# A change to a kernel

A Trainium2 kernel in raw Bass. Each change is traced through the code before it is run; then its result is given, and at the end why.

## The inputs

From the reference program:

~~~python
kernel_name = 'mk_decoder_preln_d2_seqx_r8_9af73f'
~~~

The reference program's inputs, by name, type and shape:

~~~text
x: float32 [64, 64, 128]
ctx_768: float32 [64, 64, 96]
L0_attn_W_in: float32 [512, 128]
L0_attn_conv_w: float32 [256, 1, 4]
L0_attn_conv_b: float32 [256]
L0_attn_W_x: float32 [40, 256]
L0_attn_W_dt: float32 [256, 8]
L0_attn_b_dt: float32 [256]
L0_attn_A_log: float32 [256, 16]
L0_attn_D: float32 [256]
L0_attn_W_out: float32 [128, 256]
L0_xattn_Wq: float32 [128, 128]
L0_xattn_bq: float32 [128]
L0_xattn_Wk: float32 [96, 128]
L0_xattn_bk: float32 [128]
L0_xattn_Wv: float32 [96, 128]
L0_xattn_bv: float32 [128]
L0_xattn_Wo: float32 [128, 128]
L0_xattn_bo: float32 [128]
L0_ffn_Wg: float32 [128, 8]
L0_ffn_W1: float32 [8, 128, 512]
L0_ffn_b1: float32 [8, 512]
L0_ffn_W2: float32 [8, 512, 128]
L0_ffn_b2: float32 [8, 128]
L1_attn_in_proj_weight: float32 [384, 128]
L1_attn_in_proj_bias: float32 [384]
L1_attn_out_proj_weight: float32 [128, 128]
L1_attn_out_proj_bias: float32 [128]
L1_xattn_Wq: float32 [128, 128]
L1_xattn_bq: float32 [128]
L1_xattn_Wk: float32 [96, 128]
L1_xattn_bk: float32 [128]
L1_xattn_Wv: float32 [96, 128]
L1_xattn_bv: float32 [128]
L1_xattn_Wo: float32 [128, 128]
L1_xattn_bo: float32 [128]
L1_ffn_router_w: float32 [8, 128]
L1_ffn_gate_w: float32 [8, 128, 256]
L1_ffn_gate_b: float32 [8, 256]
L1_ffn_up_w: float32 [8, 128, 256]
L1_ffn_up_b: float32 [8, 256]
L1_ffn_down_w: float32 [8, 256, 128]
L1_ffn_down_b: float32 [8, 128]
~~~

## The kernel

This version passes the check below. Parts that the changes do not touch are left out, as marked.

~~~python
import numpy as np
from contextlib import ExitStack
import concourse.bass as bass
from concourse import mybir
BATCH, SEQ, D, DC = 64, 64, 128, 96
TOKENS = BATCH * SEQ
P = 128
GROUP = 512
TILES = GROUP // P
GROUPS = TOKENS // GROUP
EXPERTS = 8
HEADS, HD = 16, 8
LN_EPS = 1e-5
# ... lines 14 to 19 left out
class Count:
    def __init__(self, sem, base=0):
        self.sem, self.base, self.n = sem, base, 0
    def at(self, n):
# ... lines 24 to 28 left out
def linker(eng, count):
    def link(ins):
        count(ins)
        eng.wait_ge(count.sem, count.at(count.n))
        return ins
    return link
def bc(ap, axis, n):
    ap = ap.unsqueeze(axis)
    shape = list(ap.shape)
    shape[axis] = n
# ... lines 39 to 41 left out
class Memory:
    def __init__(self, nc, ctx, prefix):
        self.nc, self.ctx, self.prefix = nc, ctx, prefix
        self.sems = []
    def sb(self, name, shape, dt=F32):
        return self.ctx.enter_context(self.nc.sbuf_tensor(f"{self.prefix}_{name}", shape, dt))
    def ps(self, name, shape):
        return self.ctx.enter_context(self.nc.psum_tensor(f"{self.prefix}_{name}", shape, F32))
    def sem(self, name):
        self.sems.append(self.nc.alloc_semaphore(name=f"{self.prefix}_{name}"))
        return self.sems[-1]
    def clear(self):
        self.nc.clear_and_free_semaphores(self.sems)
        self.nc.all_engine_barrier()
class LayerNorm:
    LINKS = 3
    def __init__(self, m, tiles=TILES):
        self.stats = m.sb("stats", [P, tiles, 6])
        self.sum = m.sb("ln_sum", [P, tiles])
        self.mean = m.sb("ln_mean", [P, tiles])
        self.diff = m.sb("ln_diff", [P, tiles])
        self.m2 = m.sb("ln_m2", [P, tiles])
        self.dm2 = m.sb("ln_dm2", [P, tiles])
        self.var_eps = m.sb("ln_var_eps", [P, tiles])
        self.rstd = m.sb("ln_rstd", [P, tiles])
        self.minus_half = m.sb("ln_minus_half", [P, tiles])
def layer_norm_stats(v, link, x, ln):
    for t in range(TILES):
        ins = v.bn_stats(ln.stats[:, t, :], x[:, t, :])
    link(ins)
    layer_norm_moments(v, link, ln)
def layer_norm_moments(v, link, ln):
    v.tensor_tensor(ln.sum[:, :], ln.stats[:, :, 1], ln.stats[:, :, 4], ALU.add)
    v.tensor_tensor(ln.diff[:, :], ln.stats[:, :, 1], ln.stats[:, :, 4], ALU.subtract)
    link(v.tensor_tensor(ln.m2[:, :], ln.stats[:, :, 2], ln.stats[:, :, 5], ALU.add))
# ... lines 77 to 82 stand in the diff
                              ALU.subtract, ALU.mult)
    return ins
def reach(eng, sem, value):
    if not (isinstance(value, int) and value <= 0):
        eng.wait_ge(sem, value)
def everything(t):
# ... lines 89 to 95 stand in the diff
    EXP_AND_LN = "natural_log_exp_and_others"
    PAD = TAPS - 1
    SEQS = GROUP // SEQ
# ... lines 99 to 103 left out
    HALF = GROUP // 2
    with ExitStack() as ctx:
        m = Memory(nc, ctx, pre)
        ctx.callback(m.clear)
        ident = m.sb("ident", [P, P])
# ... lines 109 to 117 left out
        ln = LayerNorm(m, LANES)
# ... lines 119 to 139 left out
        rows_bc = nc.dram_tensor(f"{pre}_rows_bc", (2, 2 * N, GROUP), F32).ap()
        pA = m.ps("pA", [P, DECAYS, SEQS, SEQ])
        pT = m.ps("pT", [P, 2, 2, 2 * P])
        pY = m.ps("pY", [P, 2, HALF])
        pM = m.ps("pM", [P, 2, GROUP])
# ... lines 145 to 150 stand in the diff
        xd_psum, low_ready, c_psum, c_ready = m.sem("xd_psum"), m.sem("low_ready"), m.sem("c_psum"), m.sem("c_ready")
        bc_ready, bc_out = m.sem("bc_ready"), m.sem("bc_out")
        b_in = [m.sem(f"b_in{i}") for i in range(CHUNKS)]
# ... lines 154 to 159 left out
        y_ready, o_psum, o_done = m.sem("y_ready"), m.sem("o_psum"), m.sem("o_done")
        block = ctx.enter_context(nc.Block())
        NW = 7
        def xg(g):
            return x[:, g * TILES:(g + 1) * TILES, :]
        def lanes(part):
            return slice((0, TILES, 2 * TILES)[part], (TILES, 2 * TILES, LANES)[part])
        def bank(name, g):
            first = {"xT": pM[:, 0, :], "x0": pM[:, 1, :], "x1": pT[:, 0, :, :].rearrange("p a b -> p (a b)"),
# ... lines 169 to 173 left out
            if g == 0 and name in first:
                return first[name]
# ... lines 176 to 179 left out
        def _(sp):
            def load(g, n, sem):
                sp.dma_start(x[:, g * TILES:(g + n) * TILES, :],
                             src.rearrange("(n p) d -> p n d", p=P)[:, g * TILES:(g + n) * TILES, :]
                             ).then_inc(sem, 16)
            load(0, 1, x_first)
            sp.dma_start(conv_w, w[pre + "_conv_w"].rearrange("a b c -> (a b c)").partition_broadcast(P)
                         ).then_inc(taps_in, 16)
            sp.dma_start(everything(w_in_t), w[f"{pre}_w_in_t"]).then_inc(taps_in, 16)
            sp.dma_start(everything(ident), w["ident"]).then_inc(ident_in, 16)
            for buf, name in ((conv_b, "conv_b"), (a_neg, "a_log"), (w_x, "w_x"), (w_dt, "w_dt"), (b_dt, "b_dt"),
                              (d_skip, "d_skip"), (w_out_t, "w_out_t")):
                sp.dma_start(everything(buf), w[f"{pre}_{name}"]).then_inc(w_in, 16)
            load(1, GROUPS - 1, x_rest)
# ... lines 194 to 197 left out
            def load_b(g, i):
                reach(sp, dbx_ready, (g - 1) * N + (i + 1) * PER)
                sp.dma_start(b_sb[:, i * PER:(i + 1) * PER, :],
                             rows_bc[g % 2, i * PER:(i + 1) * PER, :].partition_broadcast(P)).then_inc(b_in[i], 16)
            sp.wait_ge(x_first, 16)
            sp.wait_ge(x_rest, 16)
            for g in range(GROUPS):
# ... lines 205 to 210 stand in the diff
            pool.memset(xnT[:, :, 0:PAD], 0.0).then_inc(consts, 1)
            pool.memset(zeros[:, :], 0.0).then_inc(consts, 1)
            pool.wait_ge(consts, 3)
            def rstd(part):
                at = lanes(part)
                pool.wait_ge(var_ready, part + 1)
                pool.tensor_tensor(ln.rstd[:, at], ln.var_eps[:, at], ln.minus_half[:, at],
                                   ALU.pow).then_inc(rstd_ready, 1)
            def normalised(g):
                pool.wait_ge(rstd_ready, 3)
                pool.wait_ge(xT_psum, g)
                for t in range(TILES):
                    n = g * TILES + t
                    ins = pool.tensor_scalar(xn[:, t, :], xg(g)[:, t, :], ln.mean[:, n:n + 1], ln.rstd[:, n:n + 1],
                                             ALU.subtract, ALU.mult)
                ins.then_inc(xn_ready, 1)
            def soft_fix(g):
                pool.wait_ge(ln_ready, g + 1)
                pool.wait_ge(err_ready, g + 1)
                pool.tensor_tensor(lnv[:, :, :], lnv[:, :, :], e1[:, :, :], ALU.subtract).then_inc(fix_ready, 1)
# ... lines 231 to 249 left out
            rstd(0)
            rstd(1)
            rstd(2)
            pool.wait_ge(b_in[0], 16)
            pool.wait_ge(dbx_ready, 1)
            for k in range(K):
# ... lines 256 to 261 left out
                    gate(c - 1)
                if n == 13 and c + 1 < GROUPS:
                    soft_fix(c + 1)
# ... lines 265 to 270 stand in the diff
            v.wait_ge(consts, 3)
            v.wait_ge(x_first, 16)
            link = linker(v, Count(chain, 0))
            def layer_norm(part):
                if part == 1:
                    v.wait_ge(x_rest, 16)
                at = lanes(part)
                for n in range(at.start, at.stop):
                    ins = v.bn_stats(ln.stats[:, n, :], x[:, n, :])
                link(ins)
                mean_a, mean_b = ln.stats[:, at, 1], ln.stats[:, at, 4]
                v.tensor_tensor(ln.sum[:, at], mean_a, mean_b, ALU.add)
                v.tensor_tensor(ln.diff[:, at], mean_a, mean_b, ALU.subtract)
                link(v.tensor_tensor(ln.m2[:, at], ln.stats[:, at, 2], ln.stats[:, at, 5], ALU.add))
                v.tensor_scalar(ln.mean[:, at], ln.sum[:, at], 0.5, None, ALU.mult)
                v.tensor_scalar(ln.m2[:, at], ln.m2[:, at], 1.0 / D, LN_EPS, ALU.mult, ALU.add)
                link(v.scalar_tensor_tensor(ln.dm2[:, at], ln.diff[:, at], 0.25, ln.diff[:, at], ALU.mult, ALU.mult))
                v.tensor_tensor(ln.var_eps[:, at], ln.m2[:, at], ln.dm2[:, at], ALU.add).then_inc(var_ready, 1)
# ... lines 289 to 295 left out
            def first_products():
                v.wait_ge(ln_ready, 1)
                v.wait_ge(err_ready, 1)
                v.tensor_tensor(lnv[:, :, :], lnv[:, :, :], e1[:, :, :], ALU.subtract).then_inc(fix_ready, 1)
# ... lines 300 to 306 left out
            def normalised(g):
                reach(v, xT_psum, g)
                v.wait_ge(rstd_ready, g + 1)
# ... lines 310 to 315 left out
            def rounding_of_1p(g):
                v.wait_ge(soft_link, 2 * g + 2)
                v.scalar_tensor_tensor(e1[:, :, :], e1p[:, :, :], -1.0, e1[:, :, :], ALU.add,
                                       ALU.subtract).then_inc(err_ready, 1)
# ... lines 320 to 363 left out
            def residual(g):
                v.wait_ge(o_psum, g + 1)
                v.tensor_tensor(xg(g), bank("out", g).rearrange("p (t d) -> p t d", d=D), xg(g),
                                ALU.add).then_inc(o_done, 1)
# ... lines 368 to 373 left out
            v.tensor_scalar(a_neg[:, :, :], a_neg[:, :, :], -1.0, None, ALU.mult).then_inc(setup, 1)
# ... lines 375 to 377 left out
            v.wait_ge(w_in, 16 * NW)
# ... lines 379 to 387 left out
            for k in range(K + 1):
# ... lines 389 to 400 left out
                if c + 1 < GROUPS:
                    if n == 8:
                        rounding_of_1p(c + 1)
                    if n == 12:
# ... lines 405 to 410 stand in the diff
            act.preload_act_table_set(EXP_AND_LN)
            act.wait_ge(consts, 3)
# ... lines 413 to 481 left out
            act.wait_ge(w_in, 16 * NW)
# ... lines 483 to 493 left out
            for k in range(K + 2):
                c, n = k // N, k % N
                if k < K:
                    if n == 0:
                        act.wait_ge(dt_ready, c + 1)
                    if k == 0:
                        act.wait_ge(setup, 1)
# ... lines 501 to 530 left out
        def _(pe):
# ... lines 532 to 633 left out
            def project_out(g, tiles):
                if tiles[0] == 0:
                    pe.wait_ge(y_ready, g + 1)
                    pe.wait_ge(z_ready, 2 * min(g + 3, GROUPS))
                    if g + 2 >= GROUPS:
                        pe.wait_ge(o_done, g)
# ... lines 640 to 649 left out
            pe.wait_ge(w_in, 16 * NW)
# ... lines 651 to 713 left out
def sparse_ffn_phase(nc, pre, w, src, dst, gated):
# ... lines 715 to 721 left out
    LANES = GROUPS * TILES
    slots = nc.dram_tensor(f"{pre}_slots", (E * CAP + BLOCK, ROW), F32).ap()
    answers = nc.dram_tensor(f"{pre}_answers", (2 * TOKENS, D), F32).ap()
    with ExitStack() as ctx:
        m = Memory(nc, ctx, pre)
        ctx.callback(m.clear)
        ident = m.sb("ident", [P, P])
# ... lines 729 to 737 left out
        stats = m.sb("stats", [P, LANES, 6])
        ln_sum, mean, diff, m2, dm2, var_eps, rstd, minus_half = (
# ... lines 740 to 748 left out
        both = m.sb("both", [P, 2, TILES, E], BF16)
# ... lines 750 to 752 left out
        at = m.sb("at", [P, 2, TILES, E])
# ... lines 754 to 763 left out
        before = m.sb("before", [1, BLOCKS])
# ... lines 765 to 776 left out
        bank = m.ps("bank", [P, 8, GROUP])
        T0, L0, R0 = 0, 2, 4
        H0, Y0, X0 = 0, 4, 6
        consts_in, x_first, x_rest = m.sem("consts_in"), m.sem("x_first"), m.sem("x_rest")
        consts, bf_ready, ids_done = m.sem("consts"), m.sem("bf_ready"), m.sem("ids_done")
        var_ready, rstd_ready, xn_ready = m.sem("var_ready"), m.sem("rstd_ready"), m.sem("xn_ready")
# ... lines 783 to 798 left out
        NW = 7
# ... lines 800 to 802 left out
        def _(sp):
            def load(g, n, sem):
                sp.dma_start(x[:, g * TILES:(g + n) * TILES, :],
                             src.rearrange("(n p) d -> p n d", p=P)[:, g * TILES:(g + n) * TILES, :]
                             ).then_inc(sem, 16)
            load(0, 1, x_first)
            for buf, name in ((ident, "ident"), (wr, pre + "_wr"), (rev, "rev"), (tri, "tri"), (region, "region"),
                              (ids, "ids"), (plan, "plan")):
                sp.dma_start(everything(buf), w[name]).then_inc(consts_in, 16)
# ... lines 812 to 849 left out
        def _(pool):
            pool.memset(minus_half[:, :], -0.5).then_inc(consts, 1)
            pool.memset(pad[:, :, 0:D], 0.0).then_inc(consts, 1)
            pool.memset(pad[:, :, D:ROW].bitcast(I32), 2 * TOKENS).then_inc(consts, 1)
# ... lines 854 to 857 left out
            for part, (lo, hi) in enumerate(((0, TILES), (TILES, LANES))):
                pool.wait_ge(var_ready, part + 1)
                pool.tensor_tensor(rstd[:, lo:hi], var_eps[:, lo:hi], minus_half[:, lo:hi],
                                   ALU.pow).then_inc(rstd_ready, 1)
            pool.wait_ge(consts_in, 16 * NW)
# ... lines 863 to 883 left out
        def _(v):
            link = linker(v, Count(chain, 0))
            def layer_norm(lo, hi):
# ... lines 887 to 895 left out
                v.tensor_tensor(var_eps[:, lo:hi], m2[:, lo:hi], dm2[:, lo:hi], ALU.add).then_inc(var_ready, 1)
            def normal(g):
                v.wait_ge(rstd_ready, 1 if g == 0 else 2)
# ... lines 899 to 937 left out
            v.wait_ge(consts_in, 16 * NW)
# ... lines 939 to 1013 left out
        def _(act):
# ... lines 1015 to 1025 left out
            def copy_bT(j):
                act.wait_ge(bT_psum, j + 1)
                reach(act, h_psum, 2 * (j - 1))
                act.activation(xT[:, j % 2, :], bank[:, X0 + j % 2, 0:BLOCK], ACT.Identity).then_inc(bT_ready, 1)
# ... lines 1030 to 1048 left out
        def _(pe):
            pe.wait_ge(consts_in, 16 * NW)
# ... lines 1051 to 1126 left out
class Stage:
# ... lines 1128 to 1131 left out
COLS = HD + 1
HALF = P // 2
LANES = GROUPS * TILES
O_END = 2 * HEADS * COLS
# ... lines 1136 to 1163 stand in the diff
    kT = m.sb("kT", [P, 2, 4, GROUP])
    vd = m.sb("vd", [P, 2, 2 * TILES, HEADS // 2, 2, COLS])
    smax = m.sb("smax", [P, 4, 8])
# ... lines 1167 to 1172 left out
    if guarded:
        nan_sum = m.sb("nan_sum", [P, GROUP])
        nan_col = m.sb("nan_col", [P, 4])
# ... lines 1176 to 1182 stand in the diff
        alt_dram = nc.dram_tensor(f"{pre}_alt_all", (BATCH, D), F32).ap()
        st.alt = alt
        lim_done, s_neg, nan_added, k_sum = m.sem("lim_done"), m.sem("s_neg"), m.sem("nan_added"), m.sem("k_sum")
# ... lines 1186 to 1189 left out
    pS, pPT, pO, pM = bank[:, 0:4, :], bank[:, 4, :], bank[:, 5, :], bank[:, 6:8, :]
    w_in = m.sem("w_in")
    kv_first, kv_rest = m.sem("kv_first"), m.sem("kv_rest")
    consts, setup, bias_psum, bias_ready = m.sem("consts"), m.sem("setup"), m.sem("bias_psum"), m.sem("bias_ready")
    var_ready, rstd_ready, xn_ready = m.sem("var_ready"), m.sem("rstd_ready"), m.sem("xn_ready")
    xT_psum, xnT_ready = m.sem("xT_psum"), m.sem("xnT_ready")
    k_psum, k_ready, q_psum, q_ready = m.sem("k_psum"), m.sem("k_ready"), m.sem("q_psum"), m.sem("q_ready")
    v_psum, v_ready, xb_ready = m.sem("v_psum"), m.sem("v_ready"), m.sem("xb_ready")
    s_psum, max_done, s_used = m.sem("s_psum"), m.sem("max_done"), m.sem("s_used")
    exp_done, pt_psum, pt_ready = m.sem("exp_done"), m.sem("pt_psum"), m.sem("pt_ready")
    pv_psum, o_used, rden_done = m.sem("pv_psum"), m.sem("o_used"), m.sem("rden_done")
    ot_psum, ot_ready, y_psum, y_done = m.sem("ot_psum"), m.sem("ot_ready"), m.sem("y_psum"), m.sem("y_done")
# ... lines 1202 to 1209 stand in the diff
    st.xg = xg
    def sync_loads(sp):
        for buf, name in names[0::2]:
            sp.dma_start(everything(buf), w[name]).then_inc(w_in, 16)
        if not self_attn:
            sp.dma_start(kv[:, 0:GROUP], ctxT[:, 0:GROUP]).then_inc(kv_first, 16)
            sp.dma_start(kv[:, GROUP:TOKENS], ctxT[:, GROUP:TOKENS]).then_inc(kv_rest, 16)
    st.sync_loads = sync_loads
    def rstd(pool, g):
        pool.wait_ge(var_ready, g + 1)
        pool.tensor_tensor(ln.rstd[:, :], ln.var_eps[:, :], ln.minus_half[:, :], ALU.pow).then_inc(rstd_ready, 1)
    def normal(v, g):
        reach(v, xT_psum, g)
        v.wait_ge(rstd_ready, g + 1)
        layer_norm_apply(v, xg(g), ln, xn).then_inc(xn_ready, 1)
    def sync_other_rows(sp):
# ... lines 1226 to 1228 left out
        for half in range(2):
            sp.dma_start(alt[half * HALF:(half + 1) * HALF, :, :],
                         alt_dram.rearrange("(n b) d -> b n d", b=2)[half].partition_broadcast(HALF)
# ... lines 1232 to 1248 stand in the diff
            pool.wait_ge(q_ready, g + 1)
            reach(pool, nan_added, g)
            pool.tensor_tensor(nan_sum[:, :], nan_sum[:, :], qT[:, g, :], ALU.add).then_inc(nan_added, 1)
        pool.wait_ge(bias_ready, 1)
    st.pool_sum_q = pool_sum_q
    def pool_start(pool):
        pool.memset(ln.minus_half[:, :], -0.5).then_inc(consts, 1)
        pool.memset(everything(vd), 0.0).then_inc(consts, 1)
        for hl in range(2):
            pool.wait_ge(consts, 2 + hl)
            pool.memset(vd[hl * HALF:(hl + 1) * HALF, :, :, :, hl, HD:COLS], 1.0).then_inc(consts, 1)
        pool.wait_ge(consts, 4)
        rstd(pool, 0)
        rstd(pool, 1)
        pool.wait_ge(bias_ready, 1)
    st.pool_start = pool_start
    def pool_add_bias(pool, g):
        pool.wait_ge(xn_ready, g + 1)
        if guarded:
# ... lines 1268 to 1272 left out
    st.pool_add_bias, st.pool_rstd, st.normal = pool_add_bias, rstd, normal
# ... lines 1274 to 1277 left out
    def less_max(v, n):
# ... lines 1279 to 1281 left out
        if guarded:
            v.wait_ge(lim_done, n + 1)
            v.scalar_tensor_tensor(out, s, -CLAMP, bc(smax[:, n % 4, :], 2, SEQ), ALU.max,
                                   ALU.subtract).then_inc(s_used, 1)
        else:
            v.wait_ge(max_done, n + 1)
            v.tensor_tensor(out, s, bc(smax[:, n % 4, :], 2, SEQ), ALU.subtract).then_inc(s_used, 1)
# ... lines 1289 to 1300 left out
    def residual(v, g, link=None):
        v.wait_ge(xb_ready, g + 1)
        v.wait_ge(y_psum, g + 1)
        ins = v.tensor_tensor(xg(g), pM[:, 1, :].rearrange("p (t d) -> p t d", d=D), xg(g), ALU.add)
        if guarded:
# ... lines 1306 to 1312 left out
    def layer_norm(v, link, g):
        layer_norm_stats(v, link, xg(g), ln)
        v.tensor_tensor(ln.var_eps[:, :], ln.m2[:, :], ln.dm2[:, :], ALU.add).then_inc(var_ready, 1)
    st.layer_norm = layer_norm
    def vector_start(v, link, x_wait):
# ... lines 1318 to 1321 left out
        v.wait_ge(w_in, 16 * NW)
        v.tensor_scalar(bq_scaled[:, :], bq[:, :], SCALE, None, ALU.mult)
        v.tensor_copy(bv_cols[:, :], bc(bv_col[:, 0], 1, P))
        v.tensor_scalar(bk_masked[:, :], mask[:, :], bk[:, 0:1], None, ALU.mult).then_inc(setup, 1)
# ... lines 1326 to 1328 left out
        normal(v, 1)
        v.wait_ge(bias_psum, 1)
# ... lines 1331 to 1357 stand in the diff
        v.tensor_tensor(bias[:, :], pO[:, 0:D], bo[:, :], ALU.add).then_inc(bias_ready, 1)
    st.vector_start_guarded = vector_start_guarded
    def vector_guard(v, link, i):
        if i == 0:
            v.wait_ge(v_sum, 1)
            v.tensor_scalar(v_mean[:, :], pO[:, P:P + BATCH], bv_col[:, 0:1], None, ALU.add).then_inc(v_mean_ready, 1)
        if i == 1:
            v.wait_ge(alt_psum, 1)
            v.tensor_tensor(alt_rows[:, :], pO[0:BATCH, 2 * P:3 * P], bo[0:BATCH, :], ALU.add).then_inc(alt_ready, 1)
            v.wait_ge(nan_added, GROUPS)
            v.wait_ge(k_sum, 1)
            link(v.scalar_tensor_tensor(nan_sum[:, :], pM[:, 0, :], bk[:, 0:1], nan_sum[:, :], ALU.add, ALU.add))
            link(v.tensor_scalar(nan_sum[:, :], nan_sum[:, :], 0.0, None, ALU.mult))
            v.tensor_reduce(nan_col[:, 0:1], nan_sum[:, :], AX.X, ALU.add).then_inc(nan_ready, 1)
        if i == 2:
            v.wait_ge(flag_psum, 1)
            link(v.tensor_copy(nan_col[:, 1:2], pO[:, 0:1]))
            v.tensor_tensor(nan_mask[:, :], nan_col[:, 1:2], nan_col[:, 1:2], ALU.not_equal).then_inc(mask_ready, 1)
    st.vector_guard = vector_guard
    def vector_softmax(v, i):
        if i < STEPS:
            maximum(v, 2 * i)
            maximum(v, 2 * i + 1)
            if guarded:
# ... lines 1382 to 1394 left out
    def copy_k(act, g, part):
        if part == 0:
            act.wait_ge(k_psum, g + 1)
            reach(act, s_psum, (g - 1) * PER)
        for j in (2 * part, 2 * part + 1):
            ins = act.activation(kT[:, g % 2, j, :], pM[:, 1, :], ACT.Identity, bias=bk_masked[:, j:j + 1],
                                 scale=mask[:, j:j + 1])
        if part == 1:
            ins.then_inc(k_ready, 1)
    def copy_q(act, g):
        act.wait_ge(q_psum, g + 1)
        reach(act, s_psum, (g - 1) * PER)
        act.activation(qT[:, g % QS, :], pM[:, 0, :], ACT.Identity, bias=bq_scaled[:, 0:1],
                       scale=SCALE).then_inc(q_ready, 1)
    def copy_v(act, g):
        act.wait_ge(v_psum, g + 1)
        reach(act, pv_psum, (g - 1) * UNITS)
        for hl in range(2):
            lo, hi = hl * HALF, (hl + 1) * HALF
            ins = act.activation(vd[lo:hi, g % 2, :, :, hl, 0:HD],
                                 pM[lo:hi, 1, :].rearrange("p (t i d) -> p t i d", i=HEADS // 2, d=HD), ACT.Identity)
        ins.then_inc(v_ready, 1)
# ... lines 1417 to 1419 left out
    def exponent(act, n):
        if guarded:
# ... lines 1422 to 1434 left out
    def scalar_start(act):
        for buf, name in names[1::2]:
            act.dma_start(everything(buf), w[name]).then_inc(w_in, 16)
        act.dma_start(bo[:, :], w[pre + "_bo"].partition_broadcast(P)).then_inc(w_in, 16)
    st.scalar_start = scalar_start
    def scalar_first(act):
        act.wait_ge(w_in, 16 * NW)
        act.wait_ge(setup, 1)
        act.wait_ge(consts, 4)
        copy_xT(act, 0)
        copy_k(act, 0, 0)
        copy_k(act, 0, 1)
        copy_q(act, 0)
# ... lines 1448 to 1456 stand in the diff
            act.activation(pt_sb[:, g % 2, :], bank[:, g % 2, :], ACT.Identity).then_inc(xnT_ready, 1)
        for g in range(GROUPS + 1):
            if g < GROUPS:
                turned(g)
            if g >= 1:
# ... lines 1462 to 1470 stand in the diff
        soon = c + 1 < GROUPS
        if between is not None:
            between(act, i)
        if s == 3 and soon:
            if not guarded:
                copy_q(act, c + 1)
            copy_v(act, c + 1)
        if guarded and 0 <= e < STEPS:
# ... lines 1479 to 1481 left out
        if s == 2 and soon:
            copy_k(act, c + 1, 1)
        if 0 <= e < STEPS:
            exponent(act, 2 * e)
        if guarded and 0 <= e < STEPS:
            not_over_zero(act, 2 * e + 1)
        if s == 0 and soon and not guarded:
# ... lines 1489 to 1495 left out
        if s == 1 and soon:
            copy_k(act, c + 1, 0)
    st.scalar_step = scalar_step
    def turn_x(pe, g):
        pe.wait_ge(xn_ready, g + 1)
        reach(pe, ot_ready, g - 2)
        for t in range(TILES):
            ins = pe.transpose(pM[:, 0, t * P:(t + 1) * P], xn[:, t, :], ident[:, :])
        ins.then_inc(xT_psum, 1)
    def kv_of(g, lo, hi):
        return xnT[:, lo:hi] if self_attn else kv[:, g * GROUP + lo:g * GROUP + hi]
    def project_k(pe, g):
# ... lines 1508 to 1514 stand in the diff
    def project_q(pe, g):
        pe.wait_ge(xnT_ready, g + 1)
        pe.matmul(pM[:, 0, :], wq[:, :], xnT[:, :], start=True, stop=True).then_inc(q_psum, 1)
    def project_v(pe, g):
        pe.wait_ge(k_ready, g + 1)
        for b in range(2 * TILES):
            for hl in range(2):
                ins = pe.matmul(pM[hl * HALF:(hl + 1) * HALF, 1, b * HALF:(b + 1) * HALF],
                                kv_of(g, b * SEQ, (b + 1) * SEQ), wv[:, hl, :], start=True, stop=True)
        ins.then_inc(v_psum, 1)
    def scores(pe, i):
        g, pp, h = i // PER, i % PER // 2, i % 2
        if i % PER == 0:
            pe.wait_ge(q_ready, g + 1)
            pe.wait_ge(k_ready, g + 1)
        reach(pe, s_used, 2 * i - 2)
        for pl in range(2):
            for b in range(2):
                for r in (2 * h, 2 * h + 1):
                    t0 = (2 * pp + pl) * P + b * SEQ
                    ins = pe.matmul(pS[b * HALF:(b + 1) * HALF, r, pl * 256:(pl + 1) * 256],
# ... lines 1536 to 1544 left out
    def weights_times_v(pe, n):
# ... lines 1546 to 1551 left out
        for pl in range(2):
            for jj in range(2):
                for b in range(2):
                    j = 2 * r + jj
                    wide = min(3, HEADS // 2 - j)
                    at = pl * HEADS * COLS + j * 2 * COLS
                    ins = pe.matmul(pO[b * HALF:(b + 1) * HALF, at:at + wide * 2 * COLS],
# ... lines 1559 to 1562 left out
    def turn_o(pe, g):
        pe.wait_ge(o_used, 2 * g + 2)
        pe.wait_ge(q_ready, min(g + 3, GROUPS))
        reach(pe, ot_ready, g)
        for t in range(TILES):
            ins = pe.transpose(pM[:, 0, t * P:(t + 1) * P], on[:, g % 2, t, :], ident[:, :])
        ins.then_inc(ot_psum, 1)
    def project_o(pe, g):
# ... lines 1571 to 1573 left out
        for t in range(TILES):
            ins = pe.matmul(pM[:, 1, t * P:(t + 1) * P], oT[:, t * P:(t + 1) * P], wo[:, :], start=True, stop=True)
        ins.then_inc(y_psum, 1)
    def tensor_start(pe):
        pe.wait_ge(w_in, 16 * NW)
        turn_x(pe, 0)
        project_k(pe, 0)
        project_q(pe, 0)
        project_v(pe, 0)
        pe.wait_ge(setup, 1)
        pe.matmul(pO[:, 0:D], bv_cols[:, :], wo[:, :], start=True, stop=True).then_inc(bias_psum, 1)
# ... lines 1585 to 1591 stand in the diff
            for t in range(TILES):
# ... lines 1593 to 1599 stand in the diff
        for g in range(GROUPS + 1):
            if g < GROUPS:
                turned(g)
                sum_k(g)
            if g >= 1:
                pe.wait_ge(xnT_ready, g)
# ... lines 1606 to 1615 stand in the diff
        if i == 0:
            pe.wait_ge(mean_ready, 1)
            pe.matmul(pO[:, P:P + BATCH], wv_all[:, :], kv_mean[:, :], start=True, stop=True).then_inc(v_sum, 1)
        if i == 1:
            pe.wait_ge(v_mean_ready, 1)
            pe.matmul(pO[0:BATCH, 2 * P:3 * P], v_mean[:, :], wo[:, :], start=True, stop=True).then_inc(alt_psum, 1)
        if i == 2:
            pe.wait_ge(nan_ready, 1)
            pe.wait_ge(alt_ready, 1)
            pe.matmul(pO[:, 0:1], ones[:, :], nan_col[:, 0:1], start=True, stop=True).then_inc(flag_psum, 1)
    def tensor_step(pe, i, others=None):
# ... lines 1627 to 1630 left out
        if i < 2:
            for k in range(3 - i):
                pe.matmul(pPT[:, :], ident[:, :], kT[:, 0, 0, :], start=True, stop=True)
        if guarded:
# ... lines 1635 to 1639 left out
        if s == 3 and soon:
            project_v(pe, c + 1)
# ... lines 1642 to 1667 left out
def dispatch_stage(nc, m, pre, w, att, x, bank, ident, gated):
# ... lines 1669 to 1681 left out
    ln = LayerNorm(m)
# ... lines 1683 to 1690 left out
    both = m.sb("both", [P, 2, TILES, E], BF16)
# ... lines 1692 to 1694 left out
    at = m.sb("at", [P, 2, TILES, E])
# ... lines 1696 to 1705 left out
    earlier = m.sb("earlier", [1, BLOCKS])
# ... lines 1707 to 1714 left out
    consts_in, consts, bf_ready = m.sem("consts_in"), m.sem("consts"), m.sem("bf_ready")
    var_ready, rstd_ready, xn_ready, id_ready = m.sem("var_ready"), m.sem("rstd_ready"), m.sem("xn_ready"), m.sem("id_ready")
# ... lines 1717 to 1725 left out
    NW = len(names)
    xg = att.xg
    def sync_loads(sp):
        for buf, name in names:
            sp.dma_start(everything(buf), w[name]).then_inc(consts_in, 16)
        sp.wait_ge(consts, 3)
        sp.dma_start(slots[E * CAP:E * CAP + BLOCK, :].rearrange("(p s) c -> p s c", s=SUBS),
                     pad[:, :, :]).then_inc(pads_in, 16)
    st.sync_loads = sync_loads
# ... lines 1735 to 1752 left out
    def pool_start(pool):
        pool.memset(ln.minus_half[:, :], -0.5).then_inc(consts, 1)
        pool.memset(pad[:, :, 0:D], 0.0).then_inc(consts, 1)
        pool.memset(pad[:, :, D:ROW].bitcast(I32), 2 * TOKENS).then_inc(consts, 1)
# ... lines 1757 to 1760 left out
        pool.wait_ge(consts_in, 16 * NW)
    st.pool_start = pool_start
    def pool_normal(pool, g):
        pool.wait_ge(var_ready, g + 1)
        pool.tensor_tensor(ln.rstd[:, :], ln.var_eps[:, :], ln.minus_half[:, :], ALU.pow).then_inc(rstd_ready, 1)
        pool.wait_ge(rstd_ready, g + 1)
# ... lines 1767 to 1777 left out
    def vector_normal(v, g):
        v.wait_ge(rstd_ready, g + 1)
# ... lines 1780 to 1795 left out
    def vector_start(v):
        v.wait_ge(consts, 6)
        v.wait_ge(consts_in, 16 * NW)
        v.tensor_copy(tri_bf[:, :], tri[:, :]).then_inc(bf_ready, 1)
    st.vector_start = vector_start
    def stats(v, link, g):
# ... lines 1802 to 1804 left out
        v.tensor_tensor(ln.var_eps[:, :], ln.m2[:, :], ln.dm2[:, :], ALU.add).then_inc(var_ready, 1)
    st.stats = stats
    def logits_read(v, link, g):
# ... lines 1808 to 1810 left out
        v.tensor_tensor(lgs[:, g, :, :], lg, bc(max1[:, :], 2, E), ALU.subtract).then_inc(lg_read, 1)
# ... lines 1812 to 1881 left out
        ins = act.activation(e2[:, :], max2[:, :, :].rearrange("p g t -> p (g t)"), ACT.Exp)
# ... lines 1883 to 1893 left out
    def logits(pe, g):
        pe.wait_ge(xnT_ready, g + 1)
        pe.wait_ge(att.q_ready, min(g + 4, GROUPS))
# ... lines 1897 to 1932 left out
    def tensor_start(pe):
        pe.wait_ge(bf_ready, 1)
        pe.wait_ge(consts_in, 16 * NW)
    st.tensor_start = tensor_start
    return st
def expert_stage(nc, m, pre, w, d, x, bank, ident, ya, gated, homes=None):
# ... lines 1939 to 1944 left out
    H0, Y0, X0 = 0, 4, 6
# ... lines 1946 to 2057 left out
    def copy_bT(act, j):
        act.wait_ge(bT_psum, j + 1)
        reach(act, h_psum, 2 * (j - 1))
        act.activation(xT[:, j % 2, :], bank[:, X0 + j % 2, 0:BLOCK], ACT.Identity).then_inc(bT_ready, 1)
# ... lines 2062 to 2087 left out
    def hidden(pe, j):
        pe.wait_ge(bT_ready, j + 1)
        pe.wait_ge(wblk_in[j % WBUFS], 16 * (j // WBUFS + 1))
        for b in range(2):
            if gated and b == 1:
                reach(pe, gated_done, j - 1)
            else:
                reach(pe, act_done, (j - 1) if gated else 2 * (j - 2) + b + 1)
# ... lines 2096 to 2099 left out
    def output(pe, j):
        if gated:
# ... lines 2102 to 2110 left out
    def tensor_blocks(pe):
# ... lines 2112 to 2114 left out
        for j in range(BLOCKS):
            if j + 2 < BLOCKS:
                turn_block(pe, j + 2)
            if j + 1 < BLOCKS:
                hidden(pe, j + 1)
# ... lines 2120 to 2126 stand in the diff
        ma, mf = Memory(nc, ctx, apre), Memory(nc, ctx, fpre)
        ctx.callback(mf.clear)
# ... lines 2129 to 2139 stand in the diff
                 a.qT[:, :, :].rearrange("p a b -> p (a b)")) if guarded else None
        def ya(g):
            if g < GROUPS // 2:
                whole = a.kT[:, :, :, :].rearrange("p a j c -> p (a j c)")
            else:
                whole = spare[:, 0:TOKENS]
            n = TILES * 2 * D
            lo = g % (GROUPS // 2) * n
            return whole[:, lo:lo + n].rearrange("p (t k d) -> p t k d", k=2, d=D)
        f = expert_stage(nc, mf, fpre, w, d, x, bank, ident, ya, gated, homes)
        block = ctx.enter_context(nc.Block())
        parts = ((0, 1), (1, 1), (2, GROUPS - 2))
        @block.sync
        def _(sp):
            def load(part):
                g, n = parts[part]
                sp.dma_start(x[:, g * TILES:(g + n) * TILES, :],
                             src.rearrange("(n p) d -> p n d", p=P)[:, g * TILES:(g + n) * TILES, :]
# ... lines 2158 to 2165 stand in the diff
            if guarded:
                a.sync_other_rows(sp)
            d.sync_rows(sp)
# ... lines 2169 to 2173 left out
            for g in range(GROUPS):
                sp.wait_ge(f.sum_done, g + 1)
                sp.dma_start(rows(dst, g), a.xg(g)).then_inc(x_out, 16)
            sp.wait_ge(x_out, 16 * GROUPS)
        @block.gpsimd
        def _(pool):
            if guarded:
# ... lines 2181 to 2186 left out
            for i in range(LAST):
                c, s = i // PER, i % PER
                if s == 0 and c < GROUPS and not guarded:
                    a.pool_add_bias(pool, c)
                if s == 0 and in_range(c - 1) and guarded:
# ... lines 2192 to 2204 left out
        def _(v):
# ... lines 2206 to 2215 left out
            for i in range(LAST):
                c, s = i // PER, i % PER
                a.vector_softmax(v, i)
                if guarded:
                    a.vector_guard(v, link, i)
                if s == 0 and in_range(c - 2):
                    a.residual(v, c - 2, link)
                    d.stats(v, link, c - 2)
                if s == 1:
# ... lines 2225 to 2228 left out
                    if c + 2 < GROUPS and not guarded:
                        a.layer_norm(v, link, c + 2)
                if s == 2 and c + 2 < GROUPS and not guarded:
# ... lines 2232 to 2236 left out
            f.vector_blocks(v)
            v.wait_ge(d.weight_ready, 1)
            for g in range(GROUPS):
# ... lines 2240 to 2249 stand in the diff
            d.scalar_exp(act)
            d.scalar_pads(act)
            f.scalar_blocks(act)
# ... lines 2253 to 2256 left out
        def _(pe):
            if guarded:
# ... lines 2259 to 2265 left out
def self_phase(nc, pre, w, src, dst):
    LAST = STEPS + PER + 1
    with ExitStack() as ctx:
        m = Memory(nc, ctx, pre)
        ctx.callback(m.clear)
        x = m.sb("x", [P, LANES, D])
        ident = m.sb("ident", [P, P])
        bank = m.ps("bank", [P, 8, GROUP])
# ... lines 2274 to 2279 left out
        def _(sp):
            def load(part):
                g, n = parts[part]
                for half in range(2):
                    sp.dma_start(x[half * HALF:(half + 1) * HALF, g * TILES:(g + n) * TILES, :],
                                 sequence_rows(src, half, g, n)).then_inc(x_in[part], 16)
# ... lines 2286 to 2289 left out
            for g in range(GROUPS):
                sp.wait_ge(a.y_done, g + 1)
                for half in range(2):
                    sp.dma_start(sequence_rows(dst, half, g, 1),
                                 x[half * HALF:(half + 1) * HALF, g * TILES:(g + 1) * TILES, :]).then_inc(x_out, 16)
            sp.wait_ge(x_out, 16 * 2 * GROUPS)
        @block.gpsimd
        def _(pool):
# ... lines 2298 to 2305 left out
        def _(v):
# ... lines 2307 to 2321 left out
        def _(act):
# ... lines 2323 to 2327 left out
        def _(pe):
            a.tensor_start(pe)
            for i in range(LAST):
                a.tensor_step(pe, i)
# ... lines 2332 to 2340 stand in the diff
    f = {
        "x": i["x"].reshape(TOKENS, D),
        "ctxT": i["ctx_768"].reshape(TOKENS, DC).T,
        "ident": np.eye(P, dtype=np.float32),
        "mask": (np.arange(P)[:, None] // HD % 4 == np.arange(4)[None]).astype(np.float32),
# ... lines 2346 to 2359 left out
    for pre, n in (("X0", "L0_xattn_"), ("X1", "L1_xattn_")):
        f[pre + "_wq"], f[pre + "_wk"], f[pre + "_wo"] = i[n + "Wq"], i[n + "Wk"], i[n + "Wo"]
        f[pre + "_wv"], f[pre + "_bv_col"] = by_parity(i[n + "Wv"]), i[n + "bv"][:, None]
        f[pre + "_bq"], f[pre + "_bk"], f[pre + "_bo"] = i[n + "bq"][:, None], i[n + "bk"][:, None], i[n + "bo"]
# ... lines 2364 to 2401 left out
~~~

## The check

Each version is built for the chip and then run in the instruction-level simulator with its race detector on. The run must end, and the outputs must be finite and agree with the reference within bounds. A version can fail by a data race, a semaphore race, a deadlock, NaN or inf, wrong values, a read of memory that it has not written, or a refusal by the build. The simulator fills memory that was never written with NaN and refuses most reads of bytes that still belong to an earlier tile. The race detector takes semaphore waits and drains, with what follows from them, as order. Queue order serves between TensorE's matmuls and transposes, except in the row-tile case below; on another engine it does not order a compute instruction's write after an earlier compute instruction's read, whatever the distance. It also counts as data races, when nothing orders them, two engines on one PSUM bank and 32-partition quadrant, reads included; two matmuls from different row tiles of one tiling mode into one bank and quadrant; and two Pool instructions in which different Q7 cores both read or both write the same 16 partitions, the cores being counted from each operand's start partition. A wait on an engine's compute instruction covers its earlier compute instructions. Most reads of SBUF or PSUM bytes last written under another tensor's name are refused, padding included.

## Change 1, to the kernel above

~~~diff
--- before.py
+++ after.py
@@ -77,6 +77,19 @@
     v.tensor_scalar(ln.mean[:, :], ln.sum[:, :], 0.5, None, ALU.mult)
     v.tensor_scalar(ln.m2[:, :], ln.m2[:, :], 1.0 / D, LN_EPS, ALU.mult, ALU.add)
     link(v.scalar_tensor_tensor(ln.dm2[:, :], ln.diff[:, :], 0.25, ln.diff[:, :], ALU.mult, ALU.mult))
+def group_stats(v, link, ln, x, lo, hi):
+    at = slice(lo * TILES, hi * TILES)
+    for n in range(lo * TILES, hi * TILES):
+        ins = v.bn_stats(ln.stats[:, n, :], x[:, n, :])
+    link(ins)
+    mean_a, mean_b = ln.stats[:, at, 1], ln.stats[:, at, 4]
+    v.tensor_tensor(ln.sum[:, at], mean_a, mean_b, ALU.add)
+    v.tensor_tensor(ln.diff[:, at], mean_a, mean_b, ALU.subtract)
+    link(v.tensor_tensor(ln.m2[:, at], ln.stats[:, at, 2], ln.stats[:, at, 5], ALU.add))
+    v.tensor_scalar(ln.mean[:, at], ln.sum[:, at], 0.5, None, ALU.mult)
+    v.tensor_scalar(ln.m2[:, at], ln.m2[:, at], 1.0 / D, LN_EPS, ALU.mult, ALU.add)
+    link(v.scalar_tensor_tensor(ln.dm2[:, at], ln.diff[:, at], 0.25, ln.diff[:, at], ALU.mult, ALU.mult))
+    return v.tensor_tensor(ln.var_eps[:, at], ln.m2[:, at], ln.dm2[:, at], ALU.add)
 def layer_norm_apply(v, x, ln, xn):
     for t in range(TILES):
         ins = v.tensor_scalar(xn[:, t, :], x[:, t, :], ln.mean[:, t:t + 1], ln.rstd[:, t:t + 1],
@@ -89,7 +102,7 @@
     return t[tuple(slice(None) for _ in t.shape)]
 def sequence_rows(dram, half, g, n):
     return dram.rearrange("(s t u) d -> u s t d", u=2, t=BATCH // 2)[half, :, bass.ds(g * TILES, n * TILES), :]
-def mamba_phase(nc, pre, w, src, x):
+def mamba_phase(nc, pre, w, src, x, early):
     N = 16
     RANK = 8
     TAPS = 4
@@ -145,6 +158,7 @@
         (w_in, x_first, x_rest, consts, chain, setup, a_exp, a_clear) = [
             m.sem(k) for k in ("w_in", "x_first", "x_rest", "consts", "chain", "setup", "a_exp", "a_clear")]
         ident_in, taps_in, taps_ready = m.sem("ident_in"), m.sem("taps_in"), m.sem("taps_ready")
+        early_in, next_var, next_rstd = m.sem("early_in"), m.sem("next_var"), m.sem("next_rstd")
         var_ready, rstd_ready, xn_ready = m.sem("var_ready"), m.sem("rstd_ready"), m.sem("xn_ready")
         xT_psum, xnT_ready, z_psum, z_ready = m.sem("xT_psum"), m.sem("xnT_ready"), m.sem("z_psum"), m.sem("z_ready")
         xs_psum, zg_ready, xs_ready = m.sem("xs_psum"), m.sem("zg_ready"), m.sem("xs_ready")
@@ -205,6 +219,9 @@
                 send_rows(g)
                 for i in range(CHUNKS):
                     load_b(g, i)
+                if g == 1:
+                    early.load(sp, early_in)
+            sp.wait_ge(early_in, 16 * early.loads)
         @block.gpsimd
         def _(pool):
             pool.memset(ln.minus_half[:, :], -0.5).then_inc(consts, 1)
@@ -265,6 +282,12 @@
                 if n == 15 and c + 1 < GROUPS:
                     make_u(c + 1)
             gate(GROUPS - 1)
+            first = slice(0, early.POWERS * TILES)
+            pool.memset(early.ln.minus_half[:, :], -0.5).then_inc(consts, 1)
+            pool.wait_ge(consts, 4)
+            pool.wait_ge(next_var, 1)
+            pool.tensor_tensor(early.ln.rstd[:, first], early.ln.var_eps[:, first], early.ln.minus_half[:, first],
+                               ALU.pow).then_inc(next_rstd, 1)
         @block.vector
         def _(v):
             v.memset(pA[:, :, :, 0:1], 0.0).then_inc(a_clear, 1)
@@ -405,6 +428,9 @@
                         make_dt(c + 1)
             skip_first(GROUPS - 1)
             skip_last(GROUPS - 1)
+            v.wait_ge(o_done, GROUPS - 1)
+            group_stats(v, link, early.ln, x, 0, early.POWERS).then_inc(next_var, 1)
+            group_stats(v, link, early.ln, x, early.POWERS, early.STATS).then_inc(next_var, 1)
             residual(GROUPS - 1)
         @block.scalar
         def _(act):
@@ -1136,28 +1162,52 @@
 SLOTS = 6
 def in_range(g):
     return 0 <= g < GROUPS
-def attention_stage(nc, m, pre, w, x, bank, ident, ctxT=None, guarded=False):
+class EarlyInputs:
+    STATS, POWERS = GROUPS - 1, 4
+    def __init__(self, m, pre, w, ctxT):
+        self.ln = LayerNorm(m, LANES)
+        self.kv = m.sb("kv", [DC, TOKENS])
+        self.ctxT = ctxT
+        self.bo_row, self.bo = w[pre + "_bo"], m.sb("bo", [P, D])
+        sizes = (("wq", [D, P]), ("wk", [DC, P]), ("wv", [DC, 2, HALF]), ("wo", [P, D]), ("bq", [P, 1]), ("bk", [P, 1]),
+                 ("bv_col", [P, 1]), ("wv_all", [DC, P]))
+        self.buf = {k: m.sb(k, shape) for k, shape in sizes}
+        self.src = {k: w[f"{pre}_{k}"] for k, shape in sizes}
+        for k, shape in (("mask", [P, 4]), ("ident", [P, P])):
+            self.buf[k], self.src[k] = m.sb(k, shape), w[k]
+        self.loads = len(self.buf) + 2
+    def load(self, eng, sem):
+        for k in self.buf:
+            eng.dma_start(everything(self.buf[k]), self.src[k]).then_inc(sem, 16)
+        eng.dma_start(self.bo[:, :], self.bo_row.partition_broadcast(P)).then_inc(sem, 16)
+        eng.dma_start(self.kv[:, :], self.ctxT).then_inc(sem, 16)
+def attention_stage(nc, m, pre, w, x, bank, ident, ctxT=None, guarded=False, early=None):
     self_attn = ctxT is None
     C = D if self_attn else DC
     SCALE = float(HD) ** -0.5
     st = Stage()
-    wq = m.sb("wq", [D, P])
-    wk = m.sb("wk", [C, P])
-    wv = m.sb("wv", [C, 2, HALF])
-    wo = m.sb("wo", [P, D])
-    bq = m.sb("bq", [P, 1])
-    bk = m.sb("bk", [P, 1])
-    bv_col = m.sb("bv_col", [P, 1])
-    bo = m.sb("bo", [P, D])
+    if guarded:
+        wq, wk, wv, wo, bq, bk, bv_col, mask, wv_all = (early.buf[k] for k in (
+            "wq", "wk", "wv", "wo", "bq", "bk", "bv_col", "mask", "wv_all"))
+        bo = early.bo
+    else:
+        wq = m.sb("wq", [D, P])
+        wk = m.sb("wk", [C, P])
+        wv = m.sb("wv", [C, 2, HALF])
+        wo = m.sb("wo", [P, D])
+        bq = m.sb("bq", [P, 1])
+        bk = m.sb("bk", [P, 1])
+        bv_col = m.sb("bv_col", [P, 1])
+        bo = m.sb("bo", [P, D])
+        mask = m.sb("mask", [P, 4])
     bq_scaled = m.sb("bq_scaled", [P, 1])
     bk_masked = m.sb("bk_masked", [P, 4])
-    mask = m.sb("mask", [P, 4])
     bv_cols = m.sb("bv_cols", [P, P])
     bias = m.sb("bias", [P, D])
-    kv = None if self_attn else m.sb("kv", [C, TOKENS])
+    kv = early.kv if guarded else None if self_attn else m.sb("kv", [C, TOKENS])
     QS = GROUPS if guarded else 2
     CLAMP = 10000.0
-    ln = LayerNorm(m, LANES if guarded else TILES)
+    ln = early.ln if guarded else LayerNorm(m)
     xn = None if guarded else m.sb("xn", [P, TILES, D])
     xnT = None if guarded else m.sb("xnT", [D, GROUP])
     qT = m.sb("qT", [P, QS, GROUP])
@@ -1176,7 +1226,6 @@
         nan_mask = m.sb("nan_mask", [P, 1])
         ones = m.sb("ones", [P, P])
         kv_mean = m.sb("kv_mean", [C, BATCH])
-        wv_all = m.sb("wv_all", [C, P])
         v_mean = m.sb("v_mean", [P, BATCH])
         alt_rows = m.sb("alt_rows", [BATCH, D])
         alt = m.sb("alt", [P, LANES, D])
@@ -1202,8 +1251,6 @@
     st.o_used, st.y_done, st.xnT_ready, st.ot_ready, st.q_ready = o_used, y_done, xnT_ready, ot_ready, q_ready
     names = [(wq, pre + "_wq"), (wk, pre + "_wk"), (wv, pre + "_wv"), (wo, pre + "_wo"),
              (bq, pre + "_bq"), (bk, pre + "_bk"), (mask, "mask"), (bv_col, pre + "_bv_col"), (ident, "ident")]
-    if guarded:
-        names += [(wv_all, pre + "_wv_all")]
     NW = len(names) + 1
     def xg(g):
         return x[:, g * TILES:(g + 1) * TILES, :]
@@ -1232,17 +1279,16 @@
                          ).then_inc(alt_in, 16)
     st.sync_other_rows = sync_other_rows
     def pool_start_guarded(pool):
-        pool.memset(ln.minus_half[:, :], -0.5).then_inc(consts, 1)
+        late = slice(early.POWERS * TILES, LANES)
+        pool.wait_ge(var_ready, 1)
+        pool.tensor_tensor(ln.rstd[:, late], ln.var_eps[:, late], ln.minus_half[:, late], ALU.pow).then_inc(rstd_ready, 1)
         pool.memset(nan_sum[:, :], 0.0).then_inc(consts, 1)
         pool.memset(ones[:, :], 1.0).then_inc(consts, 1)
-        pool.wait_ge(consts, 3)
-        pool.wait_ge(var_ready, 1)
-        pool.tensor_tensor(ln.rstd[:, :], ln.var_eps[:, :], ln.minus_half[:, :], ALU.pow).then_inc(rstd_ready, 1)
         pool.memset(everything(vd), 0.0).then_inc(consts, 1)
         for hl in range(2):
-            pool.wait_ge(consts, 4 + hl)
+            pool.wait_ge(consts, 3 + hl)
             pool.memset(vd[hl * HALF:(hl + 1) * HALF, :, :, :, hl, HD:COLS], 1.0).then_inc(consts, 1)
-        pool.wait_ge(consts, 6)
+        pool.wait_ge(consts, 5)
     st.pool_start_guarded = pool_start_guarded
     def pool_sum_q(pool):
         for g in range(GROUPS):
@@ -1331,27 +1377,23 @@
         v.tensor_tensor(bias[:, :], pO[:, 0:D], bo[:, :], ALU.add).then_inc(bias_ready, 1)
     st.vector_start = vector_start
     def small_constants(v):
-        v.wait_ge(w_in, 16 * NW)
+        if not guarded:
+            v.wait_ge(w_in, 16 * NW)
         v.tensor_scalar(bq_scaled[:, :], bq[:, :], SCALE, None, ALU.mult)
         v.tensor_copy(bv_cols[:, :], bc(bv_col[:, 0], 1, P))
         v.tensor_scalar(bk_masked[:, :], mask[:, :], bk[:, 0:1], None, ALU.mult).then_inc(setup, 1)
     def vector_start_guarded(v, link):
-        for n in range(LANES):
-            ins = v.bn_stats(ln.stats[:, n, :], x[:, n, :])
-        link(ins)
-        layer_norm_moments(v, link, ln)
-        v.tensor_tensor(ln.var_eps[:, :], ln.m2[:, :], ln.dm2[:, :], ALU.add).then_inc(var_ready, 1)
+        group_stats(v, link, ln, x, early.STATS, GROUPS).then_inc(var_ready, 1)
         small_constants(v)
-        v.wait_ge(rstd_ready, 1)
         for g in range(GROUPS):
+            if g == early.POWERS:
+                v.wait_ge(rstd_ready, 1)
             reach(v, xT_psum, g - 1)
             for t in range(TILES):
                 n = g * TILES + t
                 ins = v.tensor_scalar(on[:, g % 2, t, :], x[:, n, :], ln.mean[:, n:n + 1], ln.rstd[:, n:n + 1],
                                       ALU.subtract, ALU.mult)
             ins.then_inc(xn_ready, 1)
-        v.wait_ge(kv_first, 16)
-        v.wait_ge(kv_rest, 16)
         link(v.tensor_reduce(kv_mean[:, :], kv[:, :].rearrange("c (b k) -> c b k", k=SEQ), AX.X, ALU.add))
         v.tensor_scalar(kv_mean[:, :], kv_mean[:, :], 1.0 / SEQ, None, ALU.mult).then_inc(mean_ready, 1)
         v.wait_ge(bias_psum, 1)
@@ -1448,9 +1490,7 @@
         copy_v(act, 0)
     st.scalar_first = scalar_first
     def scalar_first_guarded(act):
-        act.wait_ge(w_in, 16 * NW)
         act.wait_ge(setup, 1)
-        act.wait_ge(consts, 6)
         def turned(g):
             act.wait_ge(xT_psum, g + 1)
             reach(act, q_psum, g - 1)
@@ -1462,9 +1502,11 @@
                 act.wait_ge(q_psum, g)
                 act.activation(qT[:, g - 1, :], bank[:, 2 + (g - 1) % 2, :], ACT.Identity, bias=bq_scaled[:, 0:1],
                                scale=SCALE).then_inc(q_ready, 1)
-        copy_k(act, 0, 0)
-        copy_k(act, 0, 1)
-        copy_v(act, 0)
+            if g in (2, 3):
+                copy_k(act, 0, g - 2)
+            if g == 6:
+                act.wait_ge(consts, 5)
+                copy_v(act, 0)
     st.scalar_first_guarded = scalar_first_guarded
     def scalar_step(act, i, between=None):
         c, s, e = i // PER, i % PER, i - 1
@@ -1508,7 +1550,8 @@
         if self_attn:
             pe.wait_ge(xnT_ready, g + 1)
         else:
-            pe.wait_ge(kv_first if g == 0 else kv_rest, 16)
+            if not guarded:
+                pe.wait_ge(kv_first if g == 0 else kv_rest, 16)
         reach(pe, y_done, g - 2)
         reach(pe, v_ready, g)
         pe.matmul(pM[:, 1, :], wk[:, :], kv_of(g, 0, GROUP), start=True, stop=True).then_inc(k_psum, 1)
@@ -1585,7 +1628,6 @@
         pe.wait_ge(bias_ready, 1)
     st.tensor_start = tensor_start
     def tensor_start_guarded(pe):
-        pe.wait_ge(w_in, 16 * NW)
         def turned(g):
             pe.wait_ge(xn_ready, g + 1)
             reach(pe, xnT_ready, g - 1)
@@ -1593,7 +1635,6 @@
                 ins = pe.transpose(bank[:, g % 2, t * P:(t + 1) * P], on[:, g % 2, t, :], ident[:, :])
             ins.then_inc(xT_psum, 1)
         def sum_k(g):
-            pe.wait_ge(kv_first if g == 0 else kv_rest, 16)
             ins = pe.matmul(pM[:, 0, :], wk[:, :], kv_of(g, 0, GROUP), start=(g == 0), stop=(g == GROUPS - 1))
             if g == GROUPS - 1:
                 ins.then_inc(k_sum, 1)
@@ -1606,10 +1647,12 @@
                 reach(pe, q_ready, g - 2)
                 pe.matmul(bank[:, 2 + (g - 1) % 2, :], wq[:, :], pt_sb[:, (g - 1) % 2, :], start=True, stop=True
                           ).then_inc(q_psum, 1)
-        project_k(pe, 0)
-        pe.wait_ge(setup, 1)
-        pe.matmul(pO[:, 0:D], bv_cols[:, :], wo[:, :], start=True, stop=True).then_inc(bias_psum, 1)
-        project_v(pe, 0)
+            if g == 1:
+                project_k(pe, 0)
+            if g == 4:
+                pe.wait_ge(setup, 1)
+                pe.matmul(pO[:, 0:D], bv_cols[:, :], wo[:, :], start=True, stop=True).then_inc(bias_psum, 1)
+                project_v(pe, 0)
         pe.wait_ge(bias_ready, 1)
     st.tensor_start_guarded = tensor_start_guarded
     def tensor_guard(pe, i):
@@ -2120,7 +2163,7 @@
             output(pe, j)
     st.tensor_blocks = tensor_blocks
     return st
-def cross_expert_phase(nc, apre, fpre, w, src, dst, ctxT, gated, x=None):
+def cross_expert_phase(nc, apre, fpre, w, src, dst, ctxT, gated, x=None, early=None):
     LAST = STEPS + 14
     guarded = not gated
     with ExitStack() as ctx:
@@ -2129,11 +2172,11 @@
         ctx.callback(ma.clear)
         if not guarded:
             x = ma.sb("x", [P, LANES, D])
-        ident = ma.sb("ident", [P, P])
+        ident = early.buf["ident"] if guarded else ma.sb("ident", [P, P])
         bank = ma.ps("bank", [P, 8, GROUP])
         x_in = [ma.sem(f"x_in{i}") for i in range(3)]
         chain, x_out = ma.sem("chain"), ma.sem("x_out")
-        a = attention_stage(nc, ma, apre, w, x, bank, ident, ctxT, guarded)
+        a = attention_stage(nc, ma, apre, w, x, bank, ident, ctxT, guarded, early)
         spare = a.alt[:, :, :].rearrange("p n d -> p (n d)") if guarded else ma.sb("spare", [P, TOKENS])
         d = dispatch_stage(nc, mf, fpre, w, a, x, bank, ident, gated)
         homes = (a.s_sb[:, :, :].rearrange("p a b -> p (a b)"), a.pt_sb[:, :, :].rearrange("p a b -> p (a b)"),
@@ -2158,8 +2201,7 @@
                              ).then_inc(x_in[part], 16)
             if not guarded:
                 load(0)
-            a.sync_loads(sp)
-            if not guarded:
+                a.sync_loads(sp)
                 load(1)
                 load(2)
             d.sync_loads(sp)
@@ -2240,10 +2282,10 @@
                 f.vector_sum(v, link, g, d.weight)
         @block.scalar
         def _(act):
-            a.scalar_start(act)
             if guarded:
                 a.scalar_first_guarded(act)
             else:
+                a.scalar_start(act)
                 a.scalar_first(act)
             for i in range(LAST):
                 a.scalar_step(act, i, d.scalar_turned)
@@ -2332,9 +2374,11 @@
 def decoder_program(nc, w, y):
     between = [nc.dram_tensor(f"x_{i}", (TOKENS, D), F32).ap() for i in range(2)]
     with ExitStack() as ctx:
-        x = Memory(nc, ctx, "L0").sb("x", [P, LANES, D])
-        mamba_phase(nc, "M", w, w["x"], x)
-        cross_expert_phase(nc, "X0", "F0", w, None, between[0], w["ctxT"], gated=False, x=x)
+        m = Memory(nc, ctx, "L0")
+        x = m.sb("x", [P, LANES, D])
+        early = EarlyInputs(m, "X0", w, w["ctxT"])
+        mamba_phase(nc, "M", w, w["x"], x, early)
+        cross_expert_phase(nc, "X0", "F0", w, None, between[0], w["ctxT"], gated=False, x=x, early=early)
     self_phase(nc, "S1", w, between[0], between[1])
     cross_expert_phase(nc, "X1", "F1", w, between[1], y, w["ctxT"], gated=True)
 def layouts(i):
~~~

### Trace

1. The hunks in order.
- `group_stats` is a new helper over lane range `at`.
- `mamba_phase` takes `early` and adds semaphores `early_in`, `next_var`, `next_rstd`.
- SP issues `early.load` at g == 1 and waits `16 * early.loads` at its end.
- Pool appends a memset of `early.ln.minus_half`, two waits and a `pow` on lanes 0:16.
- Vector appends two `group_stats` calls before `residual(7)`.
- `EarlyInputs` owns ln, kv, bo and ten buffers. The guarded `attention_stage` takes them, and `wv_all` leaves `names`.
- `pool_start_guarded` counts `consts` to 5 and computes `rstd` for lanes 16:32 only.
- `vector_start_guarded` does group 7's statistics and drops the `kv_*` waits. `small_constants` waits `w_in` only when not guarded.
- Act and PE starts drop `w_in`. `copy_k`, `copy_v`, `project_k`, the bias matmul and `project_v` move inside the group loops.
- The guarded phase no longer calls `a.sync_loads` or `a.scalar_start`. The decoder builds `early` beside x.

2. `group_stats` on lanes 0:16. The `bn_stats` writes are closed by `link(ins)`. `sum`, `diff` and `m2` are written, and the link on `m2` covers the two before it. `mean` and in-place `m2` follow, then `dm2` with a link. The last add reads `m2` and `dm2`, both covered. The second call touches lanes 16:28, which are disjoint. Each read follows a wait on Vector's own completion.

3. Is x final when read? `residual(g)` writes `xg(g)` and increments `o_done`. `v.wait_ge(o_done, GROUPS - 1)` needs 7, so groups 0 to 6. Only `residual(GROUPS - 1)` is printed after the loop, so the first seven come before it; the loop lines that call them are left out. Ranges are 0:4 and 4:7, and group 7's x is untouched. `residual(7)` writes other bytes.

4. Can the Pool tail and Vector block each other? Pool finishes `gate(7)`, then waits `next_var` 1. Vector increments it after `skip_last(7)` and `o_done` 7, neither of which follows the new Pool code. The later `residual(7)` waits on `o_psum`, whose chain runs through `gate(7)`, already issued. No cycle appears. `consts` had 3 increments and the memset makes 4. Could the fourth meet someone's wait for 3? Vector waits 3 at its start, and the threshold is passed by three increments Pool has already waited for, so the fourth decides nothing. Pool's wait for 4 also closes `minus_half` before `pow`. Operands are SBUF fp32, legal on Pool.

5. The loads. `sizes` has 8 entries, mask and ident make 10, so `loads` = 12. `load` issues 10 + bo + kv = 12 DMAs, 192 increments, and SP waits 192, the full count. The Trainium skill's DMA page says that only the full count shows all data landed. Buffers are new and nobody touches them in the mamba phase. Destinations match shapes: kv [96, 4096] from ctxT, wv [96, 2, 64], wv_all [96, 128], bo broadcast. These were loaded before from the same sources.

6. Order across the phase. The cross phase reads kv, weights, `rstd` lanes 0:16 and `mean` with no wait. SP's wait precedes the end of its block stream, and `m.clear` performs `all_engine_barrier()`. Does a barrier cover Pool's `pow` and Vector's last writes, whose increments of `next_rstd` and second `next_var` nobody waits on? The block's exit code is not printed. Vector's `residual(7)` writes x with an increment likewise followed only by this phase end, and the old `bn_stats` read it under the checker's rule that same-engine order between Vector's compute instructions needs a wait or an explicit drain. That read was accepted, which shows the phase end drains Vector; that it drains Pool too is very likely. The clear needs the same ordering.

7. Names. The buffers live in Memory "L0", opened outside both phases, and the handles are the same objects. No `L0_` name is repeated: stats, ln_*, kv, bo, wq and so on. `attention_stage` no longer allocates guarded copies. Who writes each: ident, mask and wv_all by `early.load`; `minus_half` by Pool in full, 32 lanes; stats lanes 28:32 by the cross phase.

8. Cross-phase Pool. `pow` on 16:32 needs `var_eps` 16:28 (earlier phase) and 28:32 (`var_ready` 1). `consts`: nan_sum 1, ones 2, vd 3; wait 3, half 0 gives 4; wait 4, half 1 gives 5; wait 5. Each memset half follows the completed whole memset. `nan_sum` is complete before `pool_sum_q`.

9. Vector's group loop. Groups 0 to 3 use early `rstd`; at g == 4 it waits `rstd_ready` 1, which Pool reaches from `var_ready` 1, issued before the loop. Group 7's mean was covered by the last link.

10. PE and Act by trips.
- g=0: transposes to bank 0, `sum_k` starts bank 6.
- g=1: bank 1, `sum_k`, q matmul 0 to bank 2, then `project_k` to bank 7. Its `reach` values are -2 and 0, so no waits.
- Act g=2: `xT_psum` 3, `q_psum` 2, then `copy_k(0, 0)` waits `k_psum` 1, already issued by PE.
- Act g=3: `q_psum` 3 comes from PE's g=3, then `copy_k(0, 1)` raises `k_ready`.
- PE g=4: q matmul 3 to bank 3, `setup` from Vector, bias to bank 5, `project_v` waits `k_ready` 1. Act's g=3 needs only PE up to g=3, so it arrives.
- Act g=6: `consts` 5 from Pool, `v_psum` 1 from PE g=4.
- g=8: PE does the last q matmul and then waits `bias_ready`.
Vector's `reach(xT_psum, g - 1)` is met by earlier PE trips, so no cycle.

11. Banks. Act reads bank 7 in `copy_k` while PE writes only 0 to 3 and 6; the next write of bank 7 is behind `k_ready`. `copy_v` reads bank 7 after `v_psum`, and nothing else writes it in the start. Does `project_k` disturb the accumulation in bank 6? Its `start=True` clears bits in bank 7 only, the zero region being one bank. Bank 5 is read by Vector after `bias_psum`, and PE waits `bias_ready` before more.

12. Operands of moved code. Act waits `setup` first, which covers `bq_scaled` and `bk_masked`. PE's bias matmul waits `setup` for `bv_cols`. `copy_v` needs vd's zeros, closed by `consts` 5. `ones` is reached through `nan_ready`, behind Pool's `nan_added`.

13. Leftover waits. `w_in`, `kv_first` and `kv_rest` get no increments when guarded. The printed waits on them are guarded by `not guarded` or lie in unguarded functions. Left-out lines could hold another, but none shows.

14. Space. The mamba phase gains kv 16 KiB, about 3.5 KiB of square weights and roughly 2 KiB of ln. Its total cannot be formed from printed lines. The cross phase only changes owner.

15. Weighing. No printed fault appears. The riskiest new access is Vector's read of `ln.rstd` lanes 0:16 written by Pool in the previous phase, closed by the phase end with `self.nc.all_engine_barrier()`. Remaining risk is mamba-phase SBUF space and the unseen block exit. The forecast is a pass.

Verdict before the run: it passes the check (chance of passing: 84 in 100).

### Result

The version failed with a data race.

~~~text
PsumBankConflict: PSUM bank conflict (core 0): PE WRITE(X0_bank) and the earlier Activation READ(X0_bank) both use PSUM bank 2, partitions 0-31, and nothing orders them: the earlier instruction is Activation instruction #658 and engine PE is only synchronized with Activation instructions through #657.
Prior Instruction I-9629 : ACT Activation wait:S[X0_q_psum]>=7 out=[dt.float32@X0_qT_set+3072:[[4096, 128], [1, 512]]] in=[dt.float32@X0_bank_set+1024:[[4096, 128], [1, 512]], dt.float32@X0_bq_scaled_set:[[1, 128], [1, 1]], 0.3535533905932738, 0] func=ActivationFunctionType.Identity  update:S[X0_q_ready]++1
Current Instruction I-10848 :  PE Matmult out=[dt.float32@X0_bank_set+1024:[[4096, 64], [1, 256]]] in=[dt.float32@X0_kT_set+262144:[[4096, 32], [512, 4], [1, 64]], dt.float32@X0_qT_set+262144:[[4096, 32], [1, 64]]] start_tensor_calc=True stop_tensor_calc=True tile_size=(32, 64) tile_position=(64, 0) 
~~~

## Trying a fix

The Activation reads bank 2 with wait X0_q_psum >= 7 and writes qT at +3072, so it is the copy of q group 6 in Act's trip g == 7. The PE Matmult writes bank 2 from kT and qT in a 32-row tile: it belongs to `scores`. PE's trip g == 8 waits `xnT_ready` 8, the Act instruction just before that copy (#657), and `q_ready` 6 covers only groups 0 to 5. `scores` waits `q_ready` 1 and `k_ready` 1. Before the change, `copy_k` followed Act's whole loop, so `k_ready` 1 closed every q copy. Moving `copy_k` to trips 2 and 3 took that order away. Group 7's copy from bank 3 is exposed alike. PE has to wait `q_ready` GROUPS before the first scores; the end of `tensor_start_guarded` does so once for both banks and keeps the overlap.

~~~diff
--- before.py
+++ after.py
@@ -1654,4 +1654,5 @@
                 pe.matmul(pO[:, 0:D], bv_cols[:, :], wo[:, :], start=True, stop=True).then_inc(bias_psum, 1)
                 project_v(pe, 0)
+        pe.wait_ge(q_ready, GROUPS)
         pe.wait_ge(bias_ready, 1)
     st.tensor_start_guarded = tensor_start_guarded
~~~

`q_ready` 8 follows every Act read of banks 0 to 3 in the start, so all `scores` writes come after them. PE has already issued q matmul 7, the bias matmul and `project_v`, so Act can reach the eighth copy and no cycle forms. Bank 7 stays behind `v_ready`, and bank 5 behind `bias_ready`. A second fault hidden in left-out lines of the steps or at the phase boundary is the remaining risk, judged moderate to small. Chance of passing: 87 in 100.

The patched version passed the check.

The run confirms that the wait for `q_ready` 8 removes the conflict and that no other fault the check finds lay behind it; nothing was run on a chip. The patch cures the fault. It keeps the moved calls, but `scores(pe, 0)` writes only banks 0 and 1, already covered by `xnT_ready` 8, so its overlap with the last two q copies is given up. A guarded wait in `scores` at `i == 1` should also serve (untried).

## Why change 1 failed

The rule that decides the case is the check's rule on PSUM: two engines on one bank and 32-partition quadrant need an order between them, reads included. A wait covers an engine's instructions only up to the one that raised the count. Before the change, both `k_ready` 1 and `v_ready` 1 were raised after Act's whole group loop, and the position of `k_ready` 1 alone protected banks 2 and 3.

The Trainium skill's PSUM page says that such a collision raises an error and can return wrong read data, so on a chip the q copy could come out wrong where the two overlap (not run).

The trace in hindsight. Step 10 ended the g=8 trip at "then waits `bias_ready`" and never asked what PE does next. Step 11 then checked banks only inside the start function: "PE writes only 0 to 3 and 6". It assumed without checking that Act had finished with banks 2 and 3 when PE left `tensor_start_guarded`. That quoted list is also incomplete: PE's g=4 waits only for `xnT_ready` 4, which Act raises before `copy_k(0, 1)`, so the bias matmul can write bank 5 during that copy. This is harmless, because the copy reads bank 7.

The waits in the printed `scores` and its write to `pS` were there to be read, and the trace already had `k_ready` raised at Act's g=3. Listing Act's instructions after that point would have left two q copies that no PE wait covers.

Step 1 noted that the calls moved, but no step asked which earlier Act instructions the old `k_ready` had covered. Step 15 therefore stated falsely that no printed fault appears, and ranked the phase-crossing `ln.rstd` read as riskiest. The patched version keeps that read unchanged and passes.

To carry over. When an instruction that raises a semaphore is moved earlier on its engine, list the instructions it used to follow. For each PSUM bank and quadrant they access, find another order before a different engine accesses it, and for their SBUF operands find one before any conflicting access. Look past the end of the function as well.
